# A change to a kernel

A Trainium2 kernel in raw Bass. Each change is traced through the code before it is run; then its result is given, and at the end why.

## The inputs

From the reference program:

~~~python
kernel_name = 'mk_macaron_d1_jaxref_r8_a09fb3'
_drawn_inputs = setup_inputs
def setup_inputs(seed: int=0):
    np.random.seed(seed)
    _w = jnp.asarray
    def _L0_attn_setup():
        import jax, jax.numpy as jnp
        import numpy as np
        HIDDEN = 256
        HEADS = 16
        HEAD_DIM = HIDDEN // HEADS
        NEG = -10000000000.0
        key = jax.random.key(seed)
        k1, k2, k3 = jax.random.split(key, 3)
        x = jax.random.normal(k1, (2, 256, HIDDEN), dtype=jnp.float32)
        w_qkv = jax.random.normal(k2, (HIDDEN, 3 * HIDDEN), dtype=jnp.float32) / np.sqrt(HIDDEN)
        w_out = jax.random.normal(k3, (HIDDEN, HIDDEN), dtype=jnp.float32) / np.sqrt(HIDDEN)
        return {'x': x, 'w_qkv': w_qkv, 'w_out': w_out}
    _L0_attn_in = _L0_attn_setup()
    def _L0_ffn_setup():
        import jax, jax.numpy as jnp
        import numpy as np
        B, S, H, E, I, TOPK = (1, 128, 256, 16, 128, 2)
        SCALE = 1.0
        key = jax.random.key(seed)
        k0, k1, k2, k3 = jax.random.split(key, 4)
        hidden_states = jax.random.normal(k0, (B, S, H), dtype=jnp.float32)
        gate_w = jax.random.normal(k1, (E, H), dtype=jnp.float32) * 0.02
        gate_up_proj = jax.random.normal(k2, (E, H, 2 * I), dtype=jnp.float32) / np.sqrt(H)
        down_proj = jax.random.normal(k3, (E, I, H), dtype=jnp.float32) / np.sqrt(I)
        return {'hidden_states': hidden_states, 'gate_w': gate_w, 'gate_up_proj': gate_up_proj, 'down_proj': down_proj}
    _L0_ffn_in = _L0_ffn_setup()
    _d = {'L0_attn_x': _L0_attn_in['x'], 'L0_attn_w_qkv': _L0_attn_in['w_qkv'], 'L0_attn_w_out': _L0_attn_in['w_out'], 'L0_ffn_gate_w': _L0_ffn_in['gate_w'], 'L0_ffn_gate_up_proj': _L0_ffn_in['gate_up_proj'], 'L0_ffn_down_proj': _L0_ffn_in['down_proj']}
    _x0 = _d['L0_attn_x']
    _d['L0_attn_x'] = jax.random.normal(jax.random.fold_in(jax.random.key(seed), 1), (16, 256, 256), dtype=_x0.dtype)
    del _x0
    return _d
def setup_inputs(seed=0):
    import zlib
    import numpy as np
    out = dict(_drawn_inputs(seed))
    spreads = {}
    factors = {}
    for name, (base, spread) in spreads.items():
        noise = np.random.default_rng([zlib.crc32(name.encode()), seed]).standard_normal(out[name].shape)
        drawn = base * np.exp(spread * noise) if base else spread * noise
        out[name] = jnp.asarray(drawn.astype(out[name].dtype))
    for name, factor in factors.items():
        out[name] = (out[name] * factor).astype(out[name].dtype)
    return out
~~~

## The kernel

This version passes the check below. Parts that the changes do not touch are left out, as marked.

~~~python
import concourse.bass as bass
from concourse import mybir
from contextlib import ExitStack
F32 = mybir.dt.float32
BF16 = mybir.dt.bfloat16
F16 = mybir.dt.float16
U32 = mybir.dt.uint32
I32 = mybir.dt.int32
ALU = mybir.AluOpType
ACT = mybir.ActivationFunctionType
AX = mybir.AxisListType
P = 128
def macaron_block(nc, x_in, w_qkv, w_out, gate_w, gate_up, down, out, stages=("ffn", "attn", "ffn")):
    B, S, H = x_in.shape
    NT = B * S // P
    HC = H // P
    E = gate_w.shape[0]
    I = down.shape[1]
    TOPK = 2
    EW = 32
    NE_T = B * S * TOPK // P + E
    RING = 4
    EARLY = NT // 2
    DONE = EARLY * TOPK + E
    AHEAD = (RING, 2 * RING)
    NK = NE_T // RING
    LOADS = 4
    LATE = 4
    PLACES = 8
    EPS = 1e-5
    HEADS, D = 16, H // 16
    NEG = -1e30
    SLOTS = 7
    VW = 32
    G = HEADS // 4
    NF = stages.count("ffn")
# ... lines 37 to 39 left out
    grouped_out = nc.dram_tensor("grouped_out", [NE_T * P, H], F32).ap()
    ctx = ExitStack()
    with ctx:
        def sb(name, shape, dt=F32):
            return ctx.enter_context(nc.sbuf_tensor(name, shape, dt))
        def sem(name):
            return ctx.enter_context(nc.semaphore(name))
        bank = [ctx.enter_context(nc.psum_tensor(f"bank{i}", [P, 512], F32)) for i in range(8)]
# ... lines 48 to 53 left out
        x_sb = sb("x_sb", [P, NT, H])
# ... lines 55 to 68 left out
        minus_half = sb("minus_half", [P, NT // LOADS])
        one_e = sb("one_e", [P, 3 * E])
        seg = sb("seg", [P, E, NT])
        stats = sb("stats", [P, NT, 6])
# ... lines 73 to 76 left out
        var = sb("var", [P, NT])
        rstd = sb("rstd", [P, NT])
# ... lines 79 to 91 left out
        weight = sb("weight", [P, NT, TOPK])
# ... lines 93 to 107 left out
        slot = sb("slot", [P, NT, TOPK], U32)
# ... lines 109 to 122 left out
        wqk = sb("wqk", [P, HC, 2, 2, P])
# ... lines 124 to 127 left out
        an = sb("an", [P, 2, H])
# ... lines 129 to 131 left out
        parts = sb("parts", [P, 2, 3, 2 * S], BF16)
        left = sb("left", [P, 2, 2 * S])
# ... lines 134 to 140 left out
        wqk_in = spare[:, 0:HC * 2 * H].rearrange("p (c f) -> p c f", c=HC)
        v_sb = [sb(f"v_sb{i}", [P, 2, HEADS, VW]) for i in range(2)]
        mx = sb("mx", [P, 2, HEADS])
        nleft = sb("nleft", [P, 2, HEADS])
        nmax = sb("nmax", [P, 2, 3 * HEADS], BF16)
        nmaxT = sb("nmaxT", [3 * HEADS, S], BF16)
        moment = sb("moment", [P, 2, 2, 2])
# ... lines 148 to 150 left out
        rsum = sb("rsum", [P, 2, HEADS])
        attT = sb("attT", [P, 2, HC, P])
        gathered_rows = sb("gathered_rows", [P, RING, TOPK, H])
        got = [[gathered_rows[:, r, k, :] for k in range(TOPK)] for r in range(RING)]
        xe = [shared[:, RING * H:(RING + n) * H].rearrange("p (r h) -> p r h", r=n) for n in AHEAD]
        xeT = sb("xeT", [P, 2, HC, P])
        att = xeT[:, :, :, :].rearrange("p u c n -> p u (c n)")
# ... lines 158 to 161 left out
        mix = sb("mix", [P, 2, H])
# ... lines 163 to 187 left out
        at = {n: sem(f"{n}_at") for n in (
            "ones_set", "wqk_ready", "ln_step", "moment_ready", "var_ready", "rstd_ready", "mix_ready", "mixed", "gathered0", "gathered1",
            "gathered2", "gathered3", "an_ready", "an_transposed", "anT_ready", "qk_done", "hi_ready", "left_ready",
            "mid_ready", "low_ready", "stacked_q", "stacked_k", "v_done", "v_ready", "score_done", "max_ready", "nmax_step",
            "nmax_ready", "nmax_transposed", "nmaxT_ready", "maxed", "scoreT_done", "exp_ready", "masked", "pv_done",
            "oT_ready", "o_transposed", "rsum_ready", "att_ready", "att_transposed", "attT_ready", "proj_done", "x_done")}
        wqk_loaded = sem("wqk_loaded")
# ... lines 195 to 197 left out
        ffn = [ffn_sems(f) for f in range(NF)]
        xe_loaded = [sem(f"xe_loaded{r}") for r in range(max(AHEAD))]
        ye_stored = [sem(f"ye_stored{r}") for r in range(RING)]
# ... lines 201 to 203 left out
        def stores(f, n):
            return 16 * (f * (NE_T // RING) + n // RING)
# ... lines 206 to 217 left out
        FETCH, MIX, MOMENTS, ROOT, NORM, Q, K, V = "fetch", "mix", "moments", "root", "norm", "q", "k", "v"
        HI_Q, HI_K, LEFT_Q, LEFT_K = "hi q", "hi k", "left q", "left k"
        MID_Q, MID_K, LOW_Q, LOW_K = "mid q", "mid k", "low q", "low k"
        SCORE, MAX, T, MASK, PV, UN, TR, PR = "score", "max", "scoreT", "mask", "pv", "untranspose", "transpose", "project"
# ... lines 222 to 227 left out
        ACT_TURN = [(12, MID_Q, 0), (12, HI_K, 0), (10, T, 0), (10, T, 1), (10, T, 2), (10, T, 3), (10, T, 4),
                    (10, T, 5), (10, T, 6), (10, PV, 0), (10, T, 7), (10, T, 8), (10, PV, 1), (10, T, 9), (10, T, 10),
                    (10, T, 11), (10, PV, 2), (12, MID_K, 0), (10, PV, 3), (12, V, 0), (13, NORM, 0), (11, MAX, 0),
                    (13, HI_Q, 0), (10, TR, 0), (10, TR, 1)]
        DVE_TURN = [(17, SCORE, 7), (20, MIX, 0), (17, SCORE, 8), (17, SCORE, 9), (18, LOW_K, 0), (20, MOMENTS, 0),
                    (17, SCORE, 10), (17, SCORE, 11), (16, UN, 0), (17, MAX, 0), (16, UN, 1), (20, NORM, 0),
                    (19, LEFT_Q, 0), (16, PR, 0), (16, PR, 1), (18, SCORE, 0), (18, SCORE, 1), (18, SCORE, 2),
                    (18, SCORE, 3), (19, LEFT_K, 0), (18, SCORE, 4), (18, SCORE, 5), (19, LOW_Q, 0), (18, SCORE, 6)]
        POOL_TURN = [(8, FETCH, 2), (3, MASK, 10), (3, MASK, 11), (8, FETCH, 3), (7, ROOT, 0), (9, FETCH, 0),
                     (4, MASK, 1), (4, MASK, 2), (4, MASK, 4), (4, MASK, 5), (9, FETCH, 1), (4, MASK, 7), (4, MASK, 8)]
        SP_TURN = [(0, HI_Q, 0), (0, MID_Q, 0), (0, LOW_Q, 0), (0, HI_K, 0), (0, MID_K, 0), (0, LOW_K, 0), (-1, MAX, 0)]
        def batches(steps, part):
            for i in range(-max(o for o, _, _ in steps), B - min(o for o, _, _ in steps)):
                for o, kind, n in steps:
                    if 0 <= i + o < B:
                        part(kind, n, i + o)
        bankA, bankB, bankC = bank[5], bank[6], bank[7]
        OF = {Q: 0, HI_Q: 0, LEFT_Q: 0, MID_Q: 0, LOW_Q: 0, K: 1, HI_K: 1, LEFT_K: 1, MID_K: 1, LOW_K: 1}
        SLOT_OF = {HI_Q: (0, 3, 4), MID_Q: (1, 5), LOW_Q: (2, 6), HI_K: (0, 5, 6), MID_K: (1, 3), LOW_K: (2, 4)}
        def after(eng, s, n):
            if n > 0:
                eng.wait_ge(s, n)
        def score_of(n):
            return (0, 4 * n, 4) if n < G else (1, 2 * (n - G), 2)
# ... lines 252 to 270 stand in the diff
                    pool.sem_inc(pool_turn, 1)
                    m = (pr1 if second else pr0)[g % 2][:, :, 0:P]
                    nc.gpsimd.affine_select(out=m, in_=m, compare_op=ALU.is_ge, fill=0.0, base=0,
                                            pattern=[[0, 4], [1, P]], channel_multiplier=-1).then_inc(at["masked"], 1)
            batches(POOL_TURN, part)
        def attn_sync(sp):
            def part(kind, n, b):
                if kind == MAX:
                    after(sp, at["nmaxT_ready"], b + 1)
                    after(sp, at["scoreT_done"], 3 * G * (b - BUFS + 1))
                    sp.dma_start(qT[b % BUFS][ROWS:ROWS + 3, :, :], nmaxT[:, :]).then_inc(at["maxed"], 16)
                else:
                    x = OF[kind]
                    ready = {HI_Q: "hi_ready", HI_K: "hi_ready", MID_Q: "mid_ready", MID_K: "mid_ready"}
                    i = {HI_Q: 0, HI_K: 0, MID_Q: 1, MID_K: 1, LOW_Q: 2, LOW_K: 2}[kind]
                    after(sp, at[ready[kind] if kind in ready else "low_ready"], 2 * b + x + 1)
# ... lines 287 to 292 stand in the diff
                            .then_inc(at[("stacked_q", "stacked_k")[x]], 16)
            batches(SP_TURN, part)
        def attn_tensor(pe):
            pe.wait_ge(at["wqk_ready"], 2 * HC)
            pe.wait_ge(wv_loaded, 16)
            pe.wait_ge(wout_loaded, 16)
            pe.wait_ge(att_consts, 4)
            def part(kind, n, b):
                if kind == NORM:
                    after(pe, at["an_ready"], 2 * b + 2)
                    after(pe, at["left_ready"], 2 * b)
                    for u in range(2):
                        for c in range(HC):
                            last = nc.tensor.transpose(bankA[:, c * S + u * P:c * S + (u + 1) * P],
                                                       an[:, u, c * P:(c + 1) * P], ident[:, :])
                    last.then_inc(at["an_transposed"], 1)
                elif kind in (Q, K):
                    x, dst = OF[kind], (bankB, bankA)[OF[kind]]
                    after(pe, at["anT_ready"], b + 1)
                    if kind == Q:
                        after(pe, at["v_ready"], b)
                    for e in range(2):
                        for c in range(HC):
                            last = nc.tensor.matmul(dst[:, e * S:(e + 1) * S], wqk[:, c, x, e, :], anT[:, c, :],
                                                    start=(c == 0), stop=(c == HC - 1))
                    last.then_inc(at["qk_done"], 1)
                elif kind == V:
                    after(pe, at["left_ready"], 2 * b + 1)
                    for u in range(2):
                        for c in range(HC):
                            last = nc.tensor.matmul(bankB[:, u * H:(u + 1) * H], anT[:, c, u * P:(u + 1) * P], wv[:, c, :],
                                                    start=(c == 0), stop=(c == HC - 1))
                    last.then_inc(at["v_done"], 1)
                elif kind == SCORE:
                    u, h0, nh = score_of(n)
                    if n == 0:
# ... lines 329 to 331 left out
                    after(pe, at["max_ready"], 3 * G * b + n - 1)
                    dst, w = bank[3 + n % 2], P * (u + 1)
                    q, k = qT[b % BUFS], kT[b % BUFS]
                    for i in range(nh):
                        nc.tensor.matmul(dst[:, i * w:(i + 1) * w], q[0:ROWS, h0 + i, u * P:(u + 1) * P], k[0:ROWS, h0 + i, 0:w],
                                         start=(i == 0), stop=False, skip_group_check=True)
                    diag = dst[:, :].rearrange("p (h k) -> p h k", k=w)[:, :, u * P:(u + 1) * P]
                    nc.tensor.matmul(diag, ident_b[:, :], future[:, 0:nh, :], start=False, stop=True,
                                     skip_group_check=True).then_inc(at["score_done"], 1)
                elif kind == MAX:
# ... lines 342 to 345 left out
                    last.then_inc(at["nmax_transposed"], 1)
                elif kind == T:
                    kt, h0, nh = scoreT_of(n)
# ... lines 349 to 364 left out
                elif kind == PV:
# ... lines 366 to 371 left out
                    for kt in range(2):
                        for j in range(4):
                            rhs = pr0[n % 2][:, j, :] if kt == 0 else pr1[n % 2][:, j, :]
                            last = nc.tensor.matmul(bankC[j * VW:(j + 1) * VW, cols + kt * P:cols + S],
# ... lines 376 to 378 left out
                elif kind == UN:
                    after(pe, at["oT_ready"], G * (b + 1))
                    after(pe, at["exp_ready"], 3 * G * b + 10 + n)
                    for g in range(G):
                        last = nc.tensor.transpose(bank[n][:, g * P:(g + 1) * P], oT[:, g, n * P:(n + 1) * P], ident[:, :])
                    last.then_inc(at["o_transposed"], 1)
                elif kind == TR:
                    after(pe, at["att_ready"], 2 * b + n + 1)
                    if n:
                        after(pe, at["exp_ready"], 3 * G * (b + 1))
                    for c in range(HC):
                        last = nc.tensor.transpose((bankC, bank[2])[n][:, c * P:(c + 1) * P], att[:, n, c * P:(c + 1) * P], ident[:, :])
                    last.then_inc(at["att_transposed"], 1)
                elif kind == PR:
                    after(pe, at["attT_ready"], 2 * b + n + 1)
                    for c in range(HC):
                        last = nc.tensor.matmul(bank[n][:, 0:H], attT[:, n, c, :], wout_sb[:, c, :], start=(c == 0), stop=(c == HC - 1))
# ... lines 396 to 407 stand in the diff
                    after(act, at["v_done"], b)
                    nc.scalar.copy(anT[:, :, :].rearrange("p c n -> p (c n)"), bankA[:, :]).then_inc(at["anT_ready"], 1)
                elif kind in (HI_Q, HI_K):
                    x = OF[kind]
                    after(act, at["qk_done"], 2 * b + x + 1)
                    after(act, at[("stacked_q", "stacked_k")[x]], 16 * SLOTS * b)
                    nc.scalar.copy(parts[:, x, 0, :], (bankB, bankA)[x][:, :]).then_inc(at["hi_ready"], 1)
                elif kind in (MID_Q, MID_K):
                    x = OF[kind]
                    after(act, at["left_ready"], 2 * b + x + 1)
                    nc.scalar.copy(parts[:, x, 1, :], left[:, x, :]).then_inc(at["mid_ready"], 1)
                elif kind == V:
                    after(act, at["v_done"], b + 1)
                    after(act, at["pv_done"], G * (b - 1))
                    nc.scalar.copy(v_sb[b % 2][:, :, :, 0:D], bankB[:, :].rearrange("p (u h d) -> p u h d", u=2, d=D))\
                        .then_inc(at["v_ready"], 1)
                elif kind == PV:
                    after(act, at["pv_done"], G * b + n + 1)
                    nc.scalar.copy(oT[:, n, :], bankC[:, n % 2 * S:(n % 2 + 1) * S]).then_inc(at["oT_ready"], 1)
                elif kind == MAX:
                    after(act, at["nmax_transposed"], b + 1)
                    after(act, at["maxed"], 16 * b)
                    nc.scalar.copy(nmaxT[:, :], bank[3][:, :].bitcast(BF16)[0:3 * HEADS, 0:S]).then_inc(at["nmaxT_ready"], 1)
                elif kind == T:
                    kt, h0, nh = scoreT_of(n)
                    g = n // 3
                    after(act, at["scoreT_done"], 3 * G * b + n + 1)
                    if n % 3 == 0:
                        after(act, at["pv_done"], G * b + g - 1)
                    dst = pr1[g % 2][:, :, :] if kt else pr0[g % 2][:, h0 % 4:h0 % 4 + 2, :]
                    nc.scalar.activation(dst.rearrange("p h n -> p (h n)"), bank[n % 3][:, :], ACT.Exp).then_inc(at["exp_ready"], 1)
                elif kind == TR:
                    after(act, at["att_transposed"], 2 * b + n + 1)
# ... lines 441 to 517 stand in the diff
                sp.wait_ge(s["xn_ready"], (k * 2 + i + 1) * RING)
                sp.dma_start(normed.rearrange("(n p) h -> p n h", p=P)[:, bass.ds((k * 2 + i) * RING, RING), :],
                             rows[:, i, :, :]).then_inc(s["xn_stored"][i], 16)
            def store(r, k):
                sp.wait_ge(s["ye_ready"], k * RING + r + 1)
                sp.dma_start(grouped_out[bass.ds((k * RING + r) * P, P), :], ye[:, r, :]).then_inc(ye_stored[r], 16)
            with sp.Fori(0, NT // RING // 2) as k:
                for i in range(2):
                    store_normed(i, k)
            if f == 0:
                for g in range(0, E, 4):
                    if g == 4:
                        sp.dma_start(wqk_in, w_qkv.rearrange("(c p) f -> p c f", p=P)[:, :, 0:2 * H]).then_inc(wqk_loaded, 16)
                        sp.dma_start(wv[:, :, :], w_qkv.rearrange("(c p) f -> p c f", p=P)[:, :, 2 * H:3 * H]).then_inc(wv_loaded, 16)
                        sp.dma_start(wout_sb[:, :, :], w_out.rearrange("(c p) f -> p c f", p=P)).then_inc(wout_loaded, 16)
                    for c in range(HC):
                        sp.dma_start(wgu_sb[:, g:g + 4, c, :],
                                     gate_up[g:g + 4, c * P:(c + 1) * P, :].rearrange("e p f -> p e f")).then_inc(wgu_loaded, 16)
                    sp.dma_start(wd_sb[:, g:g + 4, :], down[g:g + 4].rearrange("e i h -> i e h")).then_inc(wd_loaded, 16)
            with sp.Fori(0, NK) as k:
# ... lines 538 to 540 left out
        def _(sp):
            step_ = NT // LOADS
            for c in range(LOADS):
                sp.dma_start(x_sb[:, c * step_:(c + 1) * step_, :], x_tiles[:, c * step_:(c + 1) * step_, :]).then_inc(x_loaded[c], 16)
# ... lines 545 to 550 left out
            with sp.Fori(0, NT // 2) as k:
                sp.wait_ge(s["x_done"], k * 2 + 2)
                sp.dma_start(out_tiles[:, bass.ds(k * 2, 2), :], x_sb[:, bass.ds(k * 2, 2), :]).then_inc(stored, 16)
            sp.wait_ge(stored, 16 * (NT // 2))
        def ffn_pool(pool, f):
            s = ffn[f]
            def inverse_root(c):
                pool.wait_ge(s["var_ready"], c + 1)
                w = NT // LOADS
                nc.gpsimd.tensor_tensor(rstd[:, c * w:(c + 1) * w], var[:, c * w:(c + 1) * w], minus_half[:, :], ALU.pow)\
                    .then_inc(s["rstd_ready"], 1)
            for c in range(LOADS):
                inverse_root(c)
            def fetch(j):
                r = j % AHEAD[f]
                if j >= AHEAD[f]:
                    pool.wait_ge(s["xe_transposed"], j - AHEAD[f] + 1)
                nc.gpsimd.indirect_dma_start(xe[f][:, r, :], None, normed,
                                             bass.IndirectOffsetOnAxis(source[:, j:j + 1], 0)).then_inc(xe_loaded[r], 16)
            def stored_up_to(n):
                for r in range(RING):
                    pool.wait_ge(ye_stored[r], stores(f, n))
            def fetch_results(t):
                if t >= LATE:
                    pool.wait_ge(s["x_done"], t - LATE + 1)
                for j in range(TOPK):
                    nc.gpsimd.indirect_dma_start(late[:, t % LATE, j, :], None, grouped_out,
                                                 bass.IndirectOffsetOnAxis(slot[:, t, j:j + 1], 0)).then_inc(s["gathered"][t % LATE], 16)
            pool.wait_ge(s["xn_transposed"], NT)
            for q in range(2):
# ... lines 581 to 589 stand in the diff
                fetch(j)
            stored_up_to(DONE)
            for t in range(EARLY):
                fetch_results(t)
                for j in range(first_mixed + 2 * t, min(first_mixed + 2 * t + 2, NE_T)):
                    fetch(j)
            stored_up_to(NE_T)
            for t in range(EARLY, NT):
                fetch_results(t)
        @block.gpsimd
        def _(pool):
            nc.gpsimd.memset(ident[:, :], 0.0).then_inc(const_step, 1)
            nc.gpsimd.memset(tri[:, :], 1.0).then_inc(const_step, 1)
# ... lines 603 to 619 left out
            nc.gpsimd.memset(minus_half[:, :], -0.5).then_inc(consts, 1)
# ... lines 621 to 632 left out
            for i in range(2):
                nc.gpsimd.memset(v_sb[i][:, :, :, D:D + 1], 1.0).then_inc(att_consts, 1)
# ... lines 635 to 639 left out
        def ffn_tensor(pe, f):
# ... lines 641 to 671 left out
            nc.tensor.matmul(bank[4][:, :], ones[:, :], picks_v, start=True, stop=True).then_inc(s["counts_done"], 1)
            pe.wait_ge(s["passed_ready"], 1)
            nc.tensor.transpose(bank[6][0:1, 0:NE_T], passed[:, :], ident[0:NE_T, 0:NE_T]).then_inc(s["passed_transposed"], 1)
# ... lines 675 to 698 left out
            def transpose_hid(u, j):
                pe.wait_ge(s["hid_ready"], j + 1)
                nc.tensor.transpose(bank[4 + u][:, 0:P], hid[:, u, :], ident[:, :]).then_inc(s["hid_transposed"], 1)
            def down_mm(u, j, e):
                pe.wait_ge(s["hidT_ready"], j + 1)
                later(pe, s["ye_ready"], j, 1, -1)
                nc.tensor.matmul(bank[6 + u][:, 0:H], hidT[:, u, :], wd_sb[:, e, :], start=True, stop=True).then_inc(s["down_done"], 1)
            pe.wait_ge(s["eid_ready"], 1)
            if f == 0:
                pe.wait_ge(wgu_loaded, 16 * HC * (E // 4))
# ... lines 709 to 743 left out
                    ffn_tensor(pe, stages[:n].count("ffn"))
                else:
                    attn_tensor(pe)
        def ffn_scalar(act, f):
            s = ffn[f]
            def route_copies(k, i):
                for r in range(RING):
                    act.wait_ge(s["xn_transposed"], k * RING + r + 1)
                    later(act, s["logitsT_done"], k, 1, -1)
                    nc.scalar.copy(xnT[:, i, r, :, :].rearrange("p c n -> p (c n)"), bank[r][:, 0:H]).then_inc(s["xnT_ready"], 1)
            def logits_copy(k, i):
                act.wait_ge(s["logitsT_done"], k + 1)
                later(act, s["logits_done"], k, 1, -1)
                nc.scalar.copy(logitsT[:, i, :], bank[4][:, 0:P]).then_inc(s["logitsT_ready"], 1)
# ... lines 758 to 760 left out
                if k:
                    logits_copy(k - 1, (k - 1) % 2)
            logits_copy(NT // RING - 1, (NT // RING - 1) % 2)
            act.wait_ge(s["logits_done"], NT // RING)
            for i in range(2):
                last = nc.scalar.activation(prob[:, i * NT // 2:(i + 1) * NT // 2, :],
                                            bank[5 + i][:, :].rearrange("p (t w) -> p t w", w=EW)[:, :, 0:E], ACT.Sigmoid)
            last.then_inc(s["prob_ready"], 1)
            def evac_in(u, j):
                act.wait_ge(s["xe_transposed"], j + 1)
                nc.scalar.copy(xeT[:, u, :, :].rearrange("p c n -> p (c n)"), bank[u][:, 0:H]).then_inc(s["xeT_ready"], 1)
            def silu_gate(u, j):
# ... lines 773 to 778 stand in the diff
            evac_in(0, 0)
            with act.Fori(0, NK - 1) as k:
                for r in range(RING):
                    evac_in((r + 1) % 2, k * RING + r + 1)
                    silu_gate(r % 2, k * RING + r)
            for r in range(RING):
                if r < RING - 1:
                    evac_in((r + 1) % 2, (NK - 1) * RING + r + 1)
                silu_gate(r % 2, (NK - 1) * RING + r)
        @block.scalar
        def _(act):
            act.dma_start(gw_sb[:, :], gate_w).then_inc(gw_loaded, 16)
            for n, st in enumerate(stages):
                if st == "ffn":
                    ffn_scalar(act, stages[:n].count("ffn"))
                else:
                    attn_scalar(act)
        def row_stats(t):
            return nc.vector.bn_stats(stats[:, t, :], x_sb[:, t, :])
        def layernorm_moments(dve, s, ts, n):
            nc.vector.tensor_tensor(msum[:, ts], stats[:, ts, 1], stats[:, ts, 4], ALU.add)
            nc.vector.tensor_tensor(mdif[:, ts], stats[:, ts, 1], stats[:, ts, 4], ALU.subtract)
            nc.vector.tensor_tensor(vsum[:, ts], stats[:, ts, 2], stats[:, ts, 5], ALU.add).then_inc(s["ln_step"], 1)
            dve.wait_ge(s["ln_step"], n * 3 + 1)
            nc.vector.tensor_scalar(mean[:, ts], msum[:, ts], 0.5, None, ALU.mult)
            nc.vector.scalar_tensor_tensor(out=mdif[:, ts], in0=mdif[:, ts], scalar=0.25, in1=mdif[:, ts],
                                           op0=ALU.mult, op1=ALU.mult).then_inc(s["ln_step"], 1)
            dve.wait_ge(s["ln_step"], n * 3 + 2)
            nc.vector.scalar_tensor_tensor(out=vsum[:, ts], in0=vsum[:, ts], scalar=1.0 / H, in1=mdif[:, ts],
                                           op0=ALU.mult, op1=ALU.add).then_inc(s["ln_step"], 1)
            dve.wait_ge(s["ln_step"], n * 3 + 3)
            nc.vector.tensor_scalar(var[:, ts], vsum[:, ts], EPS, None, ALU.add).then_inc(s["var_ready"], 1)
# ... lines 811 to 817 left out
        def ffn_vector(dve, f):
            s = ffn[f]
            per = NT // LOADS
            def moments(c):
                if f == 0:
                    dve.wait_ge(x_loaded[c], 16)
                    with dve.Fori(c * per // RING, (c + 1) * per // RING) as q:
                        for r in range(RING):
                            row_stats(q * RING + r).then_inc(s["stats_done"], 1)
# ... lines 827 to 834 left out
            for c in range(LOADS):
                if c + 1 < LOADS:
                    moments(c + 1)
                dve.wait_ge(s["rstd_ready"], c + 1)
# ... lines 839 to 855 left out
            nc.vector.tensor_tensor(picks[:, :, :], pick[0][:, :, :], pick[1][:, :, :], ALU.add).then_inc(s["picks_ready"], 1)
# ... lines 857 to 877 left out
            nc.vector.tensor_reduce(passed[:, :], past[:, :], AX.X, ALU.add).then_inc(s["passed_ready"], 1)
# ... lines 879 to 927 left out
            dve.wait_ge(s["source_done"], NT * TOPK // PLACES)
# ... lines 929 to 934 left out
            def gated(u, j):
                dve.wait_ge(s["silu_ready"], j + 1)
                nc.vector.tensor_tensor(hid[:, u, :], bank[2 + u][:, I:2 * I], silu[:, u, :], ALU.mult).then_inc(s["hid_ready"], 1)
            def evac_hid(u, j):
                dve.wait_ge(s["hid_transposed"], j + 1)
                nc.vector.tensor_copy(hidT[:, u, :], bank[4 + u][:, 0:P]).then_inc(s["hidT_ready"], 1)
            def evac_out(r, j, k):
                dve.wait_ge(s["down_done"], j + 1)
                later(dve, ye_stored[r], k, 16, stores(f, 0))
                nc.vector.tensor_copy(ye[:, r, :], bank[6 + r % 2][:, 0:H]).then_inc(s["ye_ready"], 1)
            def expert_round(k, rs):
                for r in rs:
                    j = k * RING + r
                    if exists(j - 1):
                        evac_hid((r - 1) % 2, j - 1)
                    if exists(j):
                        gated(r % 2, j)
                    if exists(j - 2):
                        evac_out((r - 2) % RING, j - 2, k - 1 if r < 2 else k)
            def combine(r, t, k):
                dve.wait_ge(s["gathered"][r], (k + 1) * (16 * TOPK))
                nc.vector.scalar_tensor_tensor(out=mix[:, r % 2, :], in0=late[:, r, 0, :], scalar=weight[:, bass.ds(t, 1), 0:1].squeeze(1),
                                               in1=x_sb[:, bass.ds(t, 1), :].squeeze(1), op0=ALU.mult, op1=ALU.add).then_inc(s["mix_ready"], 1)
                dve.wait_ge(s["mix_ready"], t + 1)
                nc.vector.scalar_tensor_tensor(out=x_sb[:, bass.ds(t, 1), :].squeeze(1), in0=late[:, r, 1, :],
                                               scalar=weight[:, bass.ds(t, 1), 1:2].squeeze(1), in1=mix[:, r % 2, :],
                                               op0=ALU.mult, op1=ALU.add).then_inc(s["x_done"], 1)
            expert_round(0, range(RING))
            expert_round(1, range(RING))
# ... lines 964 to 970 stand in the diff
                expert_round(k, range(RING))
            def mixed_round(i):
                for r in range(0, 2 * RING, 2):
                    expert_round(i * 2 + (alone + r // RING), range(r % RING, r % RING + 2))
                    combine(r // 2, i * LATE + r // 2, i)
            mixed = (NK - alone) // 2
            with dve.Fori(0, mixed) as i:
                mixed_round(i)
            expert_round(NK - 1, range(RING, RING + 2))
            with dve.Fori(mixed, NT // LATE) as k:
                for r in range(LATE):
                    combine(r, k * LATE + r, k)
        @block.vector
        def _(dve):
# ... lines 985 to 989 left out
            nc.vector.tensor_copy(token_h[:, :, :], token[:, :].unsqueeze(2).broadcast_to([P, NT, TOPK])).then_inc(halves_ready, 1)
            nc.vector.tensor_copy(gwT[:, :, 0:E], bank[7][:, 0:HC * E].rearrange("p (c e) -> p c e", e=E)).then_inc(gwT_ready, 1)
# ... lines 992 to 1013 left out
~~~

## The check

Each version is built for the chip and then run in the instruction-level simulator with its race detector on. The run must end, and the outputs must be finite and agree with the reference within bounds. A version can fail by a data race, a semaphore race, a deadlock, NaN or inf, wrong values, a read of memory that it has not written, or a refusal by the build. The simulator fills memory that was never written with NaN and refuses most reads of bytes that still belong to an earlier tile.

## Change 1, to the kernel above

~~~diff
--- before.py
+++ after.py
@@ -252,19 +252,30 @@
         def scoreT_of(n):
             g, i = n // 3, n % 3
             return (0, 4 * g + 2 * i, 2) if i < 2 else (1, 4 * g, 4)
+        def attn_fetch(pool, b):
+            for n in range(2 * TOPK):
+                attn_gather(pool, b, n)
+        def attn_gather(pool, b, n):
+            t, j = b * 2 + n // TOPK, n % TOPK
+            r = t % RING
+            if j == 0:
+                after(pool, at["mixed"], t - RING + 1)
+            results = grouped_out[0:DONE * P, :] if t < EARLY else grouped_out
+            nc.gpsimd.indirect_dma_start(got[r][j], None, results, bass.IndirectOffsetOnAxis(slot[:, t, j:j + 1], 0))\
+                .then_inc(at[f"gathered{r}"], 16)
+        def attn_root(pool, b):
+            pool.wait_ge(at["var_ready"], b + 1)
+            ts = slice(2 * b, 2 * b + 2)
+            nc.gpsimd.tensor_tensor(rstd[:, ts], var[:, ts], minus_half[:, 0:2], ALU.pow).then_inc(at["rstd_ready"], 1)
         def attn_pool(pool):
             def part(kind, n, b):
-                if kind == FETCH:
-                    t, j = b * 2 + n // TOPK, n % TOPK
-                    r = t % RING
-                    if j == 0:
-                        after(pool, at["mixed"], t - RING + 1)
-                    nc.gpsimd.indirect_dma_start(got[r][j], None, grouped_out, bass.IndirectOffsetOnAxis(slot[:, t, j:j + 1], 0))\
-                        .then_inc(at[f"gathered{r}"], 16)
-                if kind == ROOT:
-                    after(pool, at["var_ready"], b + 1)
-                    ts = slice(2 * b, 2 * b + 2)
-                    nc.gpsimd.tensor_tensor(rstd[:, ts], var[:, ts], minus_half[:, 0:2], ALU.pow).then_inc(at["rstd_ready"], 1)
+                if kind == FETCH and b > 1:
+                    if 2 * b == EARLY and n == 0:
+                        for r in range(RING):
+                            pool.wait_ge(ye_stored[r], stores(0, NE_T))
+                    attn_gather(pool, b, n)
+                if kind == ROOT and b > 0:
+                    attn_root(pool, b)
                 if kind == MASK:
                     g, second = n // 3, n % 3 == 2
                     after(pool, at["exp_ready"], 3 * G * b + n + 1)
@@ -287,6 +298,8 @@
                     after(sp, at["scoreT_done"], 3 * G * (b - BUFS + 1))
                     if b < BUFS:
                         after(sp, at["ones_set"], BUFS)
+                        for r in range(RING):
+                            sp.wait_ge(ye_stored[r], stores(0, NE_T))
                     for slot_no in SLOT_OF[kind]:
                         dst = (qT, kT)[x][b % BUFS][slot_no:ROWS:SLOTS, :, :]
                         sp.dma_start(dst.rearrange("d (h e) n -> d h (e n)", e=2), parts[:, x, i, :])\
@@ -396,12 +409,6 @@
                     last.then_inc(at["proj_done"], 1)
             batches(PE_TURN, part)
         def attn_scalar(act):
-            act.wait_ge(wqk_loaded, 16)
-            for x in range(2):
-                for c in range(HC):
-                    nc.scalar.activation(wqk[:, c, x, :, :].rearrange("p e (d h) -> p e d h", d=D),
-                                         wqk_in[:, c, x * H:(x + 1) * H].rearrange("p (h e d) -> p e d h", e=2, d=D),
-                                         ACT.Copy, scale=1.0 if x else 1.0 / float(D) ** 0.5).then_inc(at["wqk_ready"], 1)
             def part(kind, n, b):
                 if kind == NORM:
                     after(act, at["an_transposed"], b + 1)
@@ -441,77 +448,77 @@
                     nc.scalar.copy(attT[:, n, :, :].rearrange("p c n -> p (c n)"), (bankC, bank[2])[n][:, 0:H]).then_inc(at["attT_ready"], 1)
             batches(ACT_TURN, part)
         def attn_vector(dve):
-            def part(kind, n, b):
-                if kind == MIX:
-                    for u in range(2):
-                        t = b * 2 + u
-                        r = t % RING
-                        after(dve, at[f"gathered{r}"], 16 * TOPK * (t // RING + 1))
-                        nc.vector.scalar_tensor_tensor(out=mix[:, u, :], in0=got[r][0], scalar=weight[:, t, 0:1],
-                                                       in1=x_sb[:, t, :], op0=ALU.mult, op1=ALU.add).then_inc(at["mix_ready"], 1)
-                    for u in range(2):
-                        t = b * 2 + u
-                        after(dve, at["mix_ready"], t + 1)
-                        nc.vector.scalar_tensor_tensor(out=x_sb[:, t, :], in0=got[t % RING][1], scalar=weight[:, t, 1:2],
-                                                       in1=mix[:, u, :], op0=ALU.mult, op1=ALU.add).then_inc(at["mixed"], 1)
-                elif kind == MOMENTS:
-                    for u in range(2):
-                        after(dve, at["mixed"], 2 * b + u + 1)
-                        row_stats(b * 2 + u).then_inc(at["ln_step"], 1)
-                    for u in range(2):
-                        after(dve, at["ln_step"], 2 * b + u + 1)
-                        nc.vector.bn_aggr(moment[:, b % 2, u, :], stats[:, b * 2 + u, :]).then_inc(at["moment_ready"], 1)
-                    after(dve, at["moment_ready"], 2 * b + 2)
-                    nc.vector.tensor_scalar(var[:, 2 * b:2 * b + 2], moment[:, b % 2, :, 1], EPS, None, ALU.add)\
-                        .then_inc(at["var_ready"], 1)
-                elif kind == NORM:
-                    after(dve, at["rstd_ready"], b + 1)
-                    after(dve, at["an_transposed"], b)
-                    for u in range(2):
-                        t = b * 2 + u
-                        nc.vector.tensor_scalar(an[:, u, :], x_sb[:, t, :], moment[:, b % 2, u, 0:1], rstd[:, t:t + 1],
-                                                ALU.subtract, ALU.mult).then_inc(at["an_ready"], 1)
-                elif kind in (LEFT_Q, LEFT_K):
-                    x = OF[kind]
-                    after(dve, at["hi_ready"], 2 * b + x + 1)
-                    nc.vector.tensor_tensor(left[:, x, :], (bankB, bankA)[x][:, :], parts[:, x, 0, :], ALU.subtract)\
-                        .then_inc(at["left_ready"], 1)
-                elif kind in (LOW_Q, LOW_K):
-                    x = OF[kind]
-                    after(dve, at["mid_ready"], 2 * b + x + 1)
-                    nc.vector.tensor_tensor(parts[:, x, 2, :], left[:, x, :], parts[:, x, 1, :], ALU.subtract)\
-                        .then_inc(at["low_ready"], 1)
-                elif kind == SCORE:
-                    u, h0, nh = score_of(n)
-                    after(dve, at["score_done"], 3 * G * b + n + 1)
-                    nc.vector.tensor_reduce(mx[:, u, h0:h0 + nh], bank[3 + n % 2][:, :].rearrange("p (h k) -> p h k", h=nh),
-                                            AX.X, ALU.max).then_inc(at["max_ready"], 1)
-                elif kind == MAX:
-                    after(dve, at["max_ready"], 3 * G * (b + 1))
-                    after(dve, at["nmax_transposed"], b)
-                    nc.vector.tensor_scalar(nmax[:, :, 0:HEADS], mx[:, :, :], -1.0, None, ALU.mult).then_inc(at["nmax_step"], 1)
-                    after(dve, at["nmax_step"], 3 * b + 1)
-                    nc.vector.scalar_tensor_tensor(out=nleft[:, :, :], in0=mx[:, :, :], scalar=-1.0, in1=nmax[:, :, 0:HEADS],
-                                                   op0=ALU.mult, op1=ALU.subtract).then_inc(at["nmax_step"], 1)
-                    after(dve, at["nmax_step"], 3 * b + 2)
-                    nc.vector.tensor_copy(nmax[:, :, HEADS:2 * HEADS], nleft[:, :, :]).then_inc(at["nmax_step"], 1)
-                    after(dve, at["nmax_step"], 3 * b + 3)
-                    nc.vector.tensor_tensor(nmax[:, :, 2 * HEADS:3 * HEADS], nleft[:, :, :], nmax[:, :, HEADS:2 * HEADS],
-                                            ALU.subtract).then_inc(at["nmax_ready"], 1)
-                elif kind == UN:
-                    after(dve, at["o_transposed"], 2 * b + n + 1)
-                    o = bank[n][:, :].rearrange("p (h d) -> p h d", d=VW)
-                    nc.vector.reciprocal(rsum[:, n, :], o[:, :, D]).then_inc(at["rsum_ready"], 1)
-                    after(dve, at["rsum_ready"], 2 * b + n + 1)
-                    nc.vector.tensor_tensor(att[:, n, :].rearrange("p (h d) -> p h d", d=D), o[:, :, 0:D],
-                                            rsum[:, n, :].unsqueeze(2).broadcast_to([P, HEADS, D]), ALU.mult).then_inc(at["att_ready"], 1)
-                elif kind == PR:
-                    after(dve, at["proj_done"], 2 * b + n + 1)
-                    t = b * 2 + n
-                    nc.vector.tensor_tensor(x_sb[:, t, :], bank[n][:, 0:H], x_sb[:, t, :], ALU.add).then_inc(at["x_done"], 1)
-                    after(dve, at["x_done"], 2 * b + n + 1)
-                    row_stats(t)
-            batches(DVE_TURN, part)
+            batches(DVE_TURN, lambda kind, n, b: None if b == 0 and kind in (MIX, MOMENTS, NORM) else attn_part(dve, kind, n, b))
+        def attn_part(dve, kind, n, b):
+            if kind == MIX:
+                for u in range(2):
+                    t = b * 2 + u
+                    r = t % RING
+                    after(dve, at[f"gathered{r}"], 16 * TOPK * (t // RING + 1))
+                    nc.vector.scalar_tensor_tensor(out=mix[:, u, :], in0=got[r][0], scalar=weight[:, t, 0:1],
+                                                   in1=x_sb[:, t, :], op0=ALU.mult, op1=ALU.add).then_inc(at["mix_ready"], 1)
+                for u in range(2):
+                    t = b * 2 + u
+                    after(dve, at["mix_ready"], t + 1)
+                    nc.vector.scalar_tensor_tensor(out=x_sb[:, t, :], in0=got[t % RING][1], scalar=weight[:, t, 1:2],
+                                                   in1=mix[:, u, :], op0=ALU.mult, op1=ALU.add).then_inc(at["mixed"], 1)
+            elif kind == MOMENTS:
+                for u in range(2):
+                    after(dve, at["mixed"], 2 * b + u + 1)
+                    row_stats(b * 2 + u).then_inc(at["ln_step"], 1)
+                for u in range(2):
+                    after(dve, at["ln_step"], 2 * b + u + 1)
+                    nc.vector.bn_aggr(moment[:, b % 2, u, :], stats[:, b * 2 + u, :]).then_inc(at["moment_ready"], 1)
+                after(dve, at["moment_ready"], 2 * b + 2)
+                nc.vector.tensor_scalar(var[:, 2 * b:2 * b + 2], moment[:, b % 2, :, 1], EPS, None, ALU.add)\
+                    .then_inc(at["var_ready"], 1)
+            elif kind == NORM:
+                after(dve, at["rstd_ready"], b + 1)
+                after(dve, at["an_transposed"], b)
+                for u in range(2):
+                    t = b * 2 + u
+                    nc.vector.tensor_scalar(an[:, u, :], x_sb[:, t, :], moment[:, b % 2, u, 0:1], rstd[:, t:t + 1],
+                                            ALU.subtract, ALU.mult).then_inc(at["an_ready"], 1)
+            elif kind in (LEFT_Q, LEFT_K):
+                x = OF[kind]
+                after(dve, at["hi_ready"], 2 * b + x + 1)
+                nc.vector.tensor_tensor(left[:, x, :], (bankB, bankA)[x][:, :], parts[:, x, 0, :], ALU.subtract)\
+                    .then_inc(at["left_ready"], 1)
+            elif kind in (LOW_Q, LOW_K):
+                x = OF[kind]
+                after(dve, at["mid_ready"], 2 * b + x + 1)
+                nc.vector.tensor_tensor(parts[:, x, 2, :], left[:, x, :], parts[:, x, 1, :], ALU.subtract)\
+                    .then_inc(at["low_ready"], 1)
+            elif kind == SCORE:
+                u, h0, nh = score_of(n)
+                after(dve, at["score_done"], 3 * G * b + n + 1)
+                nc.vector.tensor_reduce(mx[:, u, h0:h0 + nh], bank[3 + n % 2][:, :].rearrange("p (h k) -> p h k", h=nh),
+                                        AX.X, ALU.max).then_inc(at["max_ready"], 1)
+            elif kind == MAX:
+                after(dve, at["max_ready"], 3 * G * (b + 1))
+                after(dve, at["nmax_transposed"], b)
+                nc.vector.tensor_scalar(nmax[:, :, 0:HEADS], mx[:, :, :], -1.0, None, ALU.mult).then_inc(at["nmax_step"], 1)
+                after(dve, at["nmax_step"], 3 * b + 1)
+                nc.vector.scalar_tensor_tensor(out=nleft[:, :, :], in0=mx[:, :, :], scalar=-1.0, in1=nmax[:, :, 0:HEADS],
+                                               op0=ALU.mult, op1=ALU.subtract).then_inc(at["nmax_step"], 1)
+                after(dve, at["nmax_step"], 3 * b + 2)
+                nc.vector.tensor_copy(nmax[:, :, HEADS:2 * HEADS], nleft[:, :, :]).then_inc(at["nmax_step"], 1)
+                after(dve, at["nmax_step"], 3 * b + 3)
+                nc.vector.tensor_tensor(nmax[:, :, 2 * HEADS:3 * HEADS], nleft[:, :, :], nmax[:, :, HEADS:2 * HEADS],
+                                        ALU.subtract).then_inc(at["nmax_ready"], 1)
+            elif kind == UN:
+                after(dve, at["o_transposed"], 2 * b + n + 1)
+                o = bank[n][:, :].rearrange("p (h d) -> p h d", d=VW)
+                nc.vector.reciprocal(rsum[:, n, :], o[:, :, D]).then_inc(at["rsum_ready"], 1)
+                after(dve, at["rsum_ready"], 2 * b + n + 1)
+                nc.vector.tensor_tensor(att[:, n, :].rearrange("p (h d) -> p h d", d=D), o[:, :, 0:D],
+                                        rsum[:, n, :].unsqueeze(2).broadcast_to([P, HEADS, D]), ALU.mult).then_inc(at["att_ready"], 1)
+            elif kind == PR:
+                after(dve, at["proj_done"], 2 * b + n + 1)
+                t = b * 2 + n
+                nc.vector.tensor_tensor(x_sb[:, t, :], bank[n][:, 0:H], x_sb[:, t, :], ALU.add).then_inc(at["x_done"], 1)
+                after(dve, at["x_done"], 2 * b + n + 1)
+                row_stats(t)
         def ffn_sync(sp, f):
             s = ffn[f]
             def store_normed(i, k):
@@ -581,9 +588,14 @@
                 pool.wait_ge(s["xn_stored"][q], 16 * (NT // RING // 2))
             pool.wait_ge(s["source_ready"], 1)
             if f < NF - 1:
-                for j in range(NE_T):
+                for j in range(NE_T - 2 * RING):
                     fetch(j)
-                stored_up_to(NE_T)
+                stored_up_to(DONE)
+                attn_fetch(pool, 0)
+                for j in range(NE_T - 2 * RING, NE_T):
+                    fetch(j)
+                attn_root(pool, 0)
+                attn_fetch(pool, 1)
                 return
             first_mixed = DONE + AHEAD[f] + 2
             for j in range(first_mixed):
@@ -773,6 +785,13 @@
                 act.wait_ge(s["gu_done"], j + 1)
                 nc.scalar.activation(silu[:, u, :], bank[2 + u][:, 0:I], ACT.Silu).then_inc(s["silu_ready"], 1)
             act.wait_ge(halves_ready, 3)
+            if f == 0:
+                act.wait_ge(wqk_loaded, 16)
+                for x in range(2):
+                    for c in range(HC):
+                        nc.scalar.activation(wqk[:, c, x, :, :].rearrange("p e (d h) -> p e d h", d=D),
+                                             wqk_in[:, c, x * H:(x + 1) * H].rearrange("p (h e d) -> p e d h", e=2, d=D),
+                                             ACT.Copy, scale=1.0 if x else 1.0 / float(D) ** 0.5).then_inc(at["wqk_ready"], 1)
             nc.scalar.copy(part_rep[:, :, :], lane_h[:, :].unsqueeze(2).broadcast_to([P, P, PLACES])).then_inc(s["rep_ready"], 1)
             nc.scalar.copy(tile_rep[:, :, :], tile_h[:, :].unsqueeze(2).broadcast_to([P, NE_T, PLACES])).then_inc(s["rep_ready"], 1)
             nc.scalar.preload_act_table(ACT.Silu)
@@ -964,7 +983,13 @@
             if f < NF - 1:
                 with dve.Fori(2, NK - 1) as k:
                     expert_round(k, range(RING))
-                expert_round(NK - 1, range(RING + 2))
+                expert_round(NK - 1, range(1))
+                attn_part(dve, MIX, 0, 0)
+                expert_round(NK - 1, range(1, 2))
+                attn_part(dve, MOMENTS, 0, 0)
+                expert_round(NK - 1, range(2, RING))
+                attn_part(dve, NORM, 0, 0)
+                expert_round(NK - 1, range(RING, RING + 2))
                 return
             alone = (DONE + AHEAD[f]) // RING
             with dve.Fori(2, alone) as k:
~~~

### Trace

1. Hunks in order.
 - Pool: the gather and root bodies become `attn_gather`, `attn_fetch` and `attn_root`. For t < EARLY the source is `grouped_out[0:DONE * P, :]`. FETCH is skipped for b of 0 and 1, ROOT for b = 0. A `ye_stored` wait appears at 2*b == EARLY.
 - Sync: four `ye_stored` waits before the first stacking DMAs into `qT`/`kT`.
 - Scalar: the four `wqk` conversions leave `attn_scalar` and enter `ffn_scalar` for f == 0, after `halves_ready`.
 - Vector: `part` becomes `attn_part`; MIX, MOMENTS and NORM of b = 0 are skipped in the batches.
 - ffn_pool: f = 0 fetches 72 tiles, waits for DONE, gathers b = 0, fetches 8 more, runs root 0 and gathers b = 1. `stored_up_to(NE_T)` goes.
 - ffn_vector: the last round is cut up, with MIX, MOMENTS and NORM of b = 0 between its parts.

2. Constants: NT = 32, NE_T = 64 + 16 = 80, NK = 20, EARLY = 16, DONE = 48. `stores(0, 48)` = 16 * 12 = 192, `stores(0, 80)` = 320.

3. Do the early gathers read stored rows? A value of 192 on each `ye_stored[r]` covers k = 0..11, so tiles 0..47. A later store could fill the count early only if two stores of one r were in flight. `later(dve, ye_stored[r], k, 16, stores(f, 0))` in `evac_out` precedes the `ye` write, so store k starts after store k-1 landed. That tokens of tiles 0..15 lie in rows below 48 * 128 rests on left-out slot lines. The second ffn already gathers t < EARLY after `stored_up_to(DONE)`, with slots made by the same function, which supports it.

4. Late half: FETCH 0 of b = 8 (t = 16) comes at i = -1 in POOL_TURN, and FETCH 2 of b = 8 at i = 0. So the n == 0 wait for 320 precedes every gather of t >= 16. At i = -1, FETCH 2 of b = 7 reads t = 15, still in the early slice. Ordered.

5. Ring slots: t = 0..3 use r = 0..3 once, with t - 4 + 1 <= 0 giving no wait. b = 2 has t = 4 and waits `mixed` >= 1. `gathered0` reaches 32 after t = 0, which is what MIX asks of it. The second pair on `gathered0` is issued after that mix, so increments do not blend.

6. Is there a cycle between Pool and Vector? Fetch 71 waits `xe_transposed` 68. Pool then waits for tiles 0..47. Vector does r = 0 of round 19: evac_hid 75, gated 76, evac_out 74. gated 76 needs fetch 76, which Pool issues after gathering b = 0; that gather does not need Vector's MIX. MIX then needs `gathered0` and `gathered1` at 32, already issued. MOMENTS follows gated 77 and raises `var_ready` to 1. Pool reaches root 0 after fetch 79, which waits `xe_transposed` 76 and needs no attention step. NORM follows gated 79. No cycle.

7. Scalar move: `wqk_loaded` is raised by a sync DMA issued at g == 4, after the `xn_ready` stores. The printed Scalar work before it (logits, sigmoid) is done by then. `wqk` has its own allocation, and ACT.Copy from SBUF to SBUF is legal. `wqk_in` is a view of `spare`, whose other users are left out. `wqk_ready` still reaches 4 = 2 * HC once.

8. Sync waits: sync issued all 80 stores itself, so waiting for 320 ends. They cover the aliases that `qT`/`kT` may have. Scalar's `hi` and `mid` copies go to `parts`, separately allocated. `an`, `mix`, `left`, `gathered_rows` and `moment` are separate too. `var`, `rstd` and `stats` of the ffn had their readers far earlier.

9. The removed wait also carried an order. Formerly `stored_up_to(NE_T)` preceded every gather, so MIX, NORM, `an_ready` and all PE attention work followed the last `evac_out`. Now `an_ready` reaches 2 before `expert_round(NK - 1, range(RING, RING + 2))`. That last part does: r = 4, evac_hid(1, 79) reading bank 5, then evac_out(2, 78) reading bank[6 + 0] = bank 6; r = 5, evac_out(3, 79) reading bank 7.

10. Bank 5: PE's NORM of b = 0 transposes into bankA = bank 5. PE must first issue `down_mm(1, 79)`, which waits `hidT_ready` 80, raised by the completed evac_hid 79. That read is therefore ordered first. Bank 4 closes likewise through evac_hid 78.

11. Bank 7: the first attention write is PV or TR, behind `exp_ready` work that needs stacked Q and K. Those sync DMAs now wait for all `ye_stored` at 320, hence after evac_out 79. Closed.

12. Bank 6: Q of b = 0 writes bankB = bank 6. Its waits are `anT_ready` >= 1 and `v_ready` with n = 0, which is none. `anT_ready` comes from Scalar after `an_transposed` (and `v_done` with n = 0, none). `an_transposed` comes from PE after `an_ready` 2 and `left_ready` 0, none. PE's last `down_mm(1, 79)` waits `hidT_ready` 80 and, through `later(pe, s["ye_ready"], j, 1, -1)`, `ye_ready` 78, which covers evac_out 77. evac_out 78 raises `ye_ready` to 79, and comes after evac_hid 79 on Vector.

13. Does any other printed line order evac_out 78 before Q? The entry waits of `attn_tensor` are `wqk_ready`, the weight loads and `att_consts`, all from earlier. The sync waits of hunk 2 act after `hi_ready`, which follows Q. V into bank 6 waits `left_ready` 1, issued by Vector after the tail, but V comes after Q. So for Q of b = 0 nothing printed closes it. The tail of `ffn_tensor` is left out; a wait there is not shown, and the old structure had no need for one.

14. In likely timing the four transposes and Scalar's copy give Vector time to finish the copy of bank 6, so values may be right. The order is still only timing. The Trainium skill's PSUM page requires a semaphore guard by bank and quadrant between TensorE writes and VectorE reads, and here both use bank 6 over all partitions.

15. Weighing: deadlock, gathers, ring slots and the moved conversion close. The remaining fault is the read of bank 6 by evac_out 78 against the first Q matmul of attention, unordered since the removed `stored_up_to(NE_T)`. The forecast is a data race reported there, with doubt only from the unseen tail of the PE code.

Verdict before the run: it fails with a data race (chance of passing: 32 in 100).

### Result

The version failed with a data race.

~~~text
PsumBankConflict: PSUM bank conflict (core 0): PE WRITE(bank6) and the earlier DVE READ(bank6) both use PSUM bank 6, partitions 0-31, and nothing orders them: the earlier instruction is DVE instruction #429 and engine PE is only synchronized with DVE instructions through #428.
Prior Instruction I-9369 : DVE TensorCopy wait:S[ye_stored2]>=304 out=[dt.float32@shared_set+512:[[8192, 128], [1, 256]]] in=[dt.float32@bank6_set:[[512, 128], [1, 256]]]  update:S[ye_ready_f0]++1
Current Instruction I-3114 :  PE Matmult wait:S[anT_ready_at]>=1 out=[dt.float32@bank6_set:[[512, 128], [1, 256]]] in=[dt.float32@anT_set:[[512, 128], [1, 256]], dt.float32@wqk_set:[[1024, 128], [1, 128]]] start_tensor_calc=True stop_tensor_calc=False tile_size=(128, 128) tile_position=(0, 0) 
~~~

## Trying a fix

Steps 12 and 13 found this fault. DVE #429 is `evac_out` of tile 78: its `ye_stored2` wait is 16 * 19 = 304. PE's Q matmul of b = 0 overwrites bank 6 knowing only #428, `evac_hid` 79. Q must wait for `ye_ready` of ffn 0.

~~~diff
--- before.py
+++ after.py
@@ -324,4 +324,6 @@
                     after(pe, at["anT_ready"], b + 1)
                     if kind == Q:
+                        if b == 0:
+                            pe.wait_ge(ffn[0]["ye_ready"], NE_T)
                         after(pe, at["v_ready"], b)
                     for e in range(2):
~~~

At 80, `ye_ready` covers the evacuations of tile 78 from bank 6 and tile 79 from bank 7. Vector reaches both after NORM without needing Q: `down_done` 80 comes from earlier PE work and the `ye_stored` counts from sync, so no cycle forms. The early gathers and the cut-up round remain. The remaining risk is a second conflict over aliases in left-out lines, likely covered by the stacking waits. Chance of passing: 85 in 100.

The patched version passed the check.

The run confirms that Q of b = 0 lacked an order after the bank 6 copy; it was not made on a chip. The patch cures the fault and keeps the early gathers and the cut-up round. A count of 79 would cover tile 78; 80 also makes Q wait for tile 79 in bank 7, giving up that overlap. Running NORM after the tail would also serve, with less overlap. The left-out aliases were guessed at.

## Why change 1 failed

The deciding rule, in the Trainium skill's PSUM page, is that two engines on one bank and quadrant must be ordered. Before the change, Vector ran `expert_round(NK - 1, range(RING + 2))` ahead of any attention part, so `an_ready` itself covered every evacuation. On a chip an overlap raises `PSUM_COLLISION` and colliding reads return wrong data. Whether timing gets there is not run.

The trace in hindsight. The forecast was right, and steps 9, 12 and 13 decided it. Recounted: 192, 320, fetch 71 waiting for 68, `hidT_ready` 80 and `ye_ready` 78 all hold. Step 15 ties the lost order to the removed `stored_up_to(NE_T)`. That attribution is incomplete: removing the wait alone would have left NORM behind the last `evac_out` in Vector's program order, and it is moving NORM ahead of that copy that opens the race.

The result settles the doubt of step 13: no wait in the left-out tail of `ffn_tensor` orders the pair. The patched version supports the closings of steps 6 and 10, with the gathers and bank 5 unchanged. It does not test step 11 by itself, because the added wait for `ye_ready` 80 also orders the bank 7 copy of tile 79 before the attention work that follows Q. Steps 3, 7, 8 and 11 rested partly on left-out lines: the slot computation, the other users of `spare`, the allocation of `qT` and `kT`, and PE's waits for the stacked Q and K. Step 12 relied on `later`, whose body is not printed.

To carry over. When the first step of a next phase is moved ahead of the last evacuations of the previous one, list every PSUM bank those evacuations read and find, for each, the wait or chain of waits that orders the next phase's first access by another engine to the same bank and quadrant, remembering that waits with a count of 0 at the first batch order nothing.
